# A change to a kernel

A Trainium2 kernel in raw Bass. Each change is traced through the code before it is run; then its result is given, and at the end why.

## The inputs

The reference program's inputs, by name, type and shape:

~~~text
x: float32 [16, 256, 256]
ctx_768: float32 [16, 120, 192]
mask_BxS_bf1: bool [16, 256]
mask_BxS2_bf1: bool [16, 120]
L0_xattn_Wq: float32 [256, 512]
L0_xattn_Wk: float32 [192, 512]
L0_xattn_Wv: float32 [192, 512]
L0_xattn_Wo: float32 [512, 256]
L0_xattn_bo: float32 [256]
L0_ffn_weight: float32 [256, 256]
L0_ffn_bias: float32 [256]
L1_xattn_w_q: float32 [256, 256]
L1_xattn_b_q: float32 [256]
L1_xattn_w_k: float32 [192, 256]
L1_xattn_b_k: float32 [256]
L1_xattn_w_v: float32 [192, 256]
L1_xattn_b_v: float32 [256]
L1_xattn_w_o: float32 [256, 256]
L1_xattn_b_o: float32 [256]
L1_ffn_gate_w: float32 [16, 256]
L1_ffn_expert_w: float32 [16, 256, 256]
L1_ffn_expert_b: float32 [16, 256]
L2_xattn_Wq: float32 [256, 1024]
L2_xattn_Wk: float32 [192, 1024]
L2_xattn_Wv: float32 [192, 1024]
L2_xattn_Wout: float32 [1024, 256]
L2_xattn_bout: float32 [256]
L2_ffn_ternary_weight: int32 [256, 256]
L2_ffn_bias: float32 [256]
L2_ffn_act_scale: float32 []
L3_xattn_Wq: float32 [256, 128]
L3_xattn_Wk: float32 [192, 128]
L3_xattn_Wv: float32 [192, 256]
L3_xattn_W_film_in: float32 [256, 512]
L3_xattn_b_film_in: float32 [512]
L3_xattn_W_film_out: float32 [256, 512]
L3_xattn_b_film_out: float32 [512]
L3_xattn_g_norm_in: float32 [256]
L3_xattn_b_norm_in: float32 [256]
L3_xattn_g_norm_out: float32 [256]
L3_xattn_b_norm_out: float32 [256]
L3_xattn_g_ffn: float32 [256]
L3_xattn_b_ffn: float32 [256]
L3_xattn_W1: float32 [256, 1024]
L3_xattn_b1: float32 [1024]
L3_xattn_W2: float32 [1024, 256]
L3_xattn_b2: float32 [256]
L3_xattn_log_dt: float32 [256]
L3_xattn_A_re: float32 [256, 64]
L3_xattn_A_im: float32 [256, 64]
L3_xattn_C_re: float32 [256, 64]
L3_xattn_C_im: float32 [256, 64]
L3_xattn_D_skip: float32 [256]
L3_xattn_mod_gate: float32 []
L3_ffn_Wr: float32 [8, 256]
L3_ffn_Wqkv: float32 [8, 256, 384]
L3_ffn_Wo: float32 [8, 128, 256]
~~~

## The kernel

This version passes the check below. Parts that the changes do not touch are left out, as marked.

~~~python
from contextlib import ExitStack
import numpy as np
import concourse.bass as bass
from concourse import mybir
F32 = mybir.dt.float32
BF16 = mybir.dt.bfloat16
F32R = mybir.dt.float32r
I32 = mybir.dt.int32
U32 = mybir.dt.uint32
U8 = mybir.dt.uint8
ALU = mybir.AluOpType
ACT = mybir.ActivationFunctionType
AX = mybir.AxisListType
P = 128
B, S, D = 16, 256, 256
NCTX, DC = 120, 192
LANES = S // P
TILES = B * LANES
DK = D // P
CP = DC // 2
# ... lines 21 to 24 left out
        self.sem, self.base = sem, 0
    def count(self, n):
        return self.base + n + 1
class Chain:
    def __init__(self, eng, sem):
        self.eng, self.sem, self.n = eng, sem, 0
    def restart(self):
        if self.n:
            self.eng.sem_clear(self.sem)
        self.n = 0
    def restart_always(self):
        self.eng.sem_clear(self.sem)
        self.n = 0
    def link(self, instruction):
        self.n += 1
        instruction.then_inc(self.sem, 1)
        self.eng.wait_ge(self.sem, self.n)
def program(nc, io, out, stages):
    with ExitStack() as ctx:
        whole = Whole(nc, io, ctx)
        load_x(nc, whole)
        held, held_for_one = ctx.enter_context(ExitStack()), ctx.enter_context(ExitStack())
        for lifetime, stage in stages:
# ... lines 48 to 59 left out
class Whole:
    def __init__(self, nc, io, ctx):
        self.nc, self.io = nc, io
        self.x_res = ctx.enter_context(nc.sbuf_tensor("x_res", [P, TILES + 1, D], F32))
        self.ident = ctx.enter_context(nc.sbuf_tensor("ident", [P, P], F32))
        self.ident16 = ctx.enter_context(nc.sbuf_tensor("ident16", [P, P], BF16))
        self.ones = ctx.enter_context(nc.sbuf_tensor("ones", [P, P], F32))
# ... lines 67 to 71 left out
        self.psum = ctx.enter_context(nc.psum_tensor("psum", [P, 8, 512], F32))
        self.counters = {}
        self.held = {}
        self.ctx = ctx
        self.chains = {e: ctx.enter_context(nc.semaphore(f"{e}_chain")) for e in ("dve", "pool", "act")}
    def counter(self, name):
        if name not in self.counters:
            self.counters[name] = Counter(self.ctx.enter_context(self.nc.semaphore(name)))
        return self.counters[name]
    def lane(self, s):
        return self.psum[:, 4 * s:4 * s + 4, :]
    def advance(self, **events):
        for name, n in events.items():
            self.counters[name].base += n
# ... lines 86 to 88 left out
def load_x(nc, w):
    loaded = w.counter("inputs_loaded")
    for name in LOOKED_BACK:
        w.counter(name).base = HEAD_START
    with nc.Block() as block:
        @block.sync
        def _(sp):
            for name in LOOKED_BACK:
                sp.sem_inc(w.counter(name).sem, HEAD_START)
            x_tiles = w.io["x"].rearrange("b (l p) d -> p (b l) d", p=P)
            step = TILES // 4
            for c in range(4):
                sp.dma_start(w.x_res[:, c * step:(c + 1) * step, :],
                             x_tiles[:, c * step:(c + 1) * step, :]).then_inc(loaded.sem, 16)
            sp.dma_start(w.ident[:, :], w.io["ident"]).then_inc(loaded.sem, 16)
            sp.wait_ge(loaded.sem, 16 * 5)
        @block.vector
        def _(dve):
            dve.memset(w.ones[:, :], 1.0)
            dve.memset(w.x_res[:, TILES, :], 0.0)
            dve.memset(w.neg_half[:, :], -0.5)
            dve.memset(w.eps[:, :], LN_EPS)
            dve.wait_ge(loaded.sem, 16 * 5)
            dve.tensor_copy(w.ident16[:, :], w.ident[:, :])
    loaded.base += 16 * 5
def store_x(nc, w, out):
    stored = w.counter("output_stored")
    with nc.Block() as block:
        @block.sync
        def _(sp):
            out_tiles = out.rearrange("b (l p) d -> p (b l) d", p=P)
            step = TILES // 4
            for c in range(4):
                sp.dma_start(out_tiles[:, c * step:(c + 1) * step, :],
                             w.x_res[:, c * step:(c + 1) * step, :]).then_inc(stored.sem, 16)
            sp.wait_ge(stored.sem, 16 * 4)
def layernorm_stats(dve, w, chain, u, s):
    chain.link(dve.bn_stats(w.stats[:, s, :], w.x_res[:, u, :]))
    dve.bn_aggr(w.mean_var[:, s, :], w.stats[:, s, :]).then_inc(w.counter("stats_ready").sem, 1)
def layernorm_rstd(pool, w, chain, u, s):
    pool.wait_ge(w.counter("stats_ready").sem, w.counter("stats_ready").count(u))
    chain.link(pool.tensor_tensor(w.rstd[:, s:s + 1], w.mean_var[:, s, 1:2], w.eps[:, 0:1], ALU.add))
    pool.tensor_tensor(w.rstd[:, s:s + 1], w.rstd[:, s:s + 1], w.neg_half[:, 0:1],
                       ALU.pow).then_inc(w.counter("rstd_ready").sem, 1)
def layernorm_apply(dve, w, xn, u, s):
    dve.wait_ge(w.counter("rstd_ready").sem, w.counter("rstd_ready").count(u))
    return dve.tensor_scalar(xn, w.x_res[:, u, :], w.mean_var[:, s, 0:1], w.rstd[:, s:s + 1],
                             ALU.subtract, ALU.mult)
def transpose_tile(pe, w, xn, bank, ident):
# ... lines 138 to 143 stand in the diff
    parts = inner // P
    per = P // pad
    scale = float(dim) ** -0.5
    def prefetch(nc, w, ctx):
        io = w.io
        def sb(name, shape, dt=F32):
            return ctx.enter_context(nc.sbuf_tensor(f"{tag}_{name}", shape, dt))
        wq = sb("wq", [P, DK, inner])
        wk = sb("wk", [CP, 2, inner])
        wv = sb("wv", [CP, 2, inner])
        wo = sb("wo", [P, parts, D])
        bo = sb("bo", [2, D])
        ctx_t = sb("ctx_t", [CP, 2, B, NCTX])
        bq = sb("bq", [P, parts])
        bk = sb("bk", [P, parts])
        bv = sb("bv", [2, inner])
        padded = pad != dim
        biased = q_b is not None
        cleared = w.counter("weights_cleared")
        loaded = w.counter(f"{tag}_weights_loaded")
        loads = []
        if padded:
            for k in range(DK):
                loads.append((wq[:, k, :].rearrange("p (h e) -> p h e", e=pad)[:, :, 0:dim],
                              io[q_w][k * P:(k + 1) * P, :].rearrange("p (h e) -> p h e", e=dim)))
            for k in range(2):
                for dst, src in ((wk, io[k_w]), (wv, io[v_w])):
                    loads.append((dst[:, k, :].rearrange("p (h e) -> p h e", e=pad)[:, :, 0:dim],
                                  src[k * CP:(k + 1) * CP, :].rearrange("p (h e) -> p h e", e=dim)))
            for r in range(per):
                loads.append((wo[r * pad:r * pad + dim, :, :],
                              io[o_w].rearrange("(k r e) n -> r e k n", r=per, e=dim)[r]))
        else:
            loads.append((wq[:, :, :], io[q_w].rearrange("(k p) n -> p k n", p=P)))
            loads.append((wk[:, :, :], io[k_w].rearrange("(k p) n -> p k n", p=CP)))
            loads.append((wv[:, :, :], io[v_w].rearrange("(k p) n -> p k n", p=CP)))
            loads.append((wo[:, :, :], io[o_w].rearrange("(k p) n -> p k n", p=P)))
# ... lines 181 to 190 left out
        with nc.allow_non_contiguous_dma(reason="padded weights"), nc.Block() as block:
            @block.sync
            def _(sp):
                if padded:
                    sp.wait_ge(cleared.sem, cleared.count(0))
                for dst, src in loads:
                    sp.dma_start(dst, src).then_inc(loaded.sem, 16)
            @block.gpsimd
            def _(pool):
                if padded:
                    for t in (wq, wk, wv, wo):
                        pool.memset(t[:, :, :], 0.0)
                    for t in (bq, bk):
                        pool.memset(t[:, :], 0.0)
                    pool.memset(bv[:, :], 0.0).then_inc(cleared.sem, 1)
        if padded:
            cleared.base += 1
        w.held[tag] = (wq, wk, wv, wo, bo, ctx_t, bq, bk, bv, 16 * len(loads))
    def stage(nc, w, ctx):
        def sb(name, shape, dt=F32):
            return ctx.enter_context(nc.sbuf_tensor(f"{tag}_{name}", shape, dt))
        wq, wk, wv, wo, bo, ctx_t, bq, bk, bv, all_loaded = w.held[tag]
        loaded = w.counter(f"{tag}_weights_loaded")
        biased = q_b is not None
        bo_high = sb("bo_high", [2, D], F32R)
        bo_parts = sb("bo_parts", [2, D], F32R)
        bv_high = sb("bv_high", [2, inner], F32R)
        bv_parts = sb("bv_parts", [2, inner], F32R)
        is_low = sb("is_low", [2, 1])
        ones_r = sb("ones_r", [2, P], F32R)
        ctx_b = sb("ctx_b", [CP, 2, NCTX])
        k_t = sb("k_t", [P, parts, NCTX])
        v = sb("v", [NCTX, inner])
        xn = sb("xn", [P, LANES, D])
        xn_t = sb("xn_t", [P, DK, P])
        q_t = sb("q_t", [P, parts, P])
        top = sb("top", [P, per, parts])
        total = sb("total", [P, per, parts])
        prob = sb("prob", [P, LANES, per, parts, NCTX])
        prob_t = sb("prob_t", [NCTX, per, parts, P])
        attn_t = sb("attn_t", [P, parts, P])
        sig = w.counter
        ctx_copied, k_psum, k_ready, v_psum, v_ready = (
            sig(n) for n in ("ctx_copied", "k_psum", "k_ready", "v_psum", "v_ready"))
        xn_ready, xn_t_psum, xn_t_ready = sig("xn_ready"), sig("xn_t_psum"), sig("xn_t_ready")
        q_psum, q_ready = sig("q_psum"), sig("q_ready")
        scores_psum, shifted, exped = sig("scores_psum"), sig("shifted"), sig("exped")
        normalised, rows_split = sig("normalised"), sig("rows_split")
        prob_t_psum, prob_t_ready = sig("prob_t_psum"), sig("prob_t_ready")
        attn_psum, attn_ready = sig("attn_psum"), sig("attn_ready")
        out_psum, x_updated = sig("out_psum"), sig("x_updated")
        scores = w.psum[:, 0:per, 0:parts * NCTX].rearrange("p r (k j) -> p r k j", j=NCTX)
        softmax_is_long = per > 2
        def turns(eng, turn):
            def some(t):
                return lambda ahead: 0 <= t + ahead < TILES
# ... lines 247 to 253 left out
        with nc.Block() as block:
            @block.gpsimd
            def _(pool):
                chain = Chain(pool, w.chains["pool"])
                pool.wait_ge(loaded.sem, all_loaded)
                def turn(t, s, batch, exists):
# ... lines 260 to 263 left out
                    if s == 0 and exists(2):
                        if exists(0):
                            pool.wait_ge(v_psum.sem, v_psum.count(batch))
                        pool.tensor_copy(ctx_b[:, :, :], ctx_t[:, :, batch + 1, :]).then_inc(ctx_copied.sem, 1)
# ... lines 268 to 270 left out
            def _(dve):
                chain = Chain(dve, w.chains["dve"])
                dve.wait_ge(loaded.sem, all_loaded)
# ... lines 274 to 279 left out
                dve.engine_nop().then_inc(rows_split.sem, 1)
                def keep_queries(u):
                    dve.wait_ge(q_psum.sem, q_psum.count(u))
# ... lines 283 to 289 left out
                def turn(t, s, batch, exists):
# ... lines 291 to 293 left out
                    all_keys = [P, per, parts, NCTX]
# ... lines 295 to 322 left out
            def _(act):
                act.wait_ge(loaded.sem, all_loaded)
                def turn(t, s, batch, exists):
# ... lines 326 to 339 left out
                    if exists(1):
                        act.wait_ge(shifted.sem, shifted.count(t + 1))
                        act.activation(prob[:, 1 - s, :, :, :], prob[:, 1 - s, :, :, :], ACT.Exp,
                                       scale=scale).then_inc(exped.sem, 1)
# ... lines 344 to 354 left out
            def _(pe):
                pe.wait_ge(loaded.sem, all_loaded)
                pe.wait_ge(rows_split.sem, rows_split.count(0))
                def turn(t, s, batch, exists):
                    if exists(1):
# ... lines 360 to 364 left out
                        for r in range(per):
                            for k in range(parts):
                                rows = slice(r * pad, (r + 1) * pad)
# ... lines 368 to 425 left out
        w.advance(rows_split=1, **{name: TILES for name in (
            "stats_ready", "rstd_ready", "xn_ready", "xn_t_psum", "xn_t_ready", "q_psum", "q_ready",
            "scores_psum", "shifted", "exped", "normalised", "attn_psum", "attn_ready", "out_psum",
            "x_updated")})
        w.advance(prob_t_psum=TILES * per, prob_t_ready=TILES * per)
    return prefetch, stage
def quantised_stage(tag, prepare):
    per_token = tag == "int8"
    def stage(nc, w, ctx):
        io = w.io
        def sb(name, shape, dt=F32):
            return ctx.enter_context(nc.sbuf_tensor(f"{tag}_{name}", shape, dt))
# ... lines 438 to 441 left out
        xn = sb("xn", [P, LANES, D])
# ... lines 443 to 448 left out
        sig = w.counter
        xn_ready, xn_t_psum, xn_t_ready = sig("xn_ready"), sig("xn_t_psum"), sig("xn_t_ready")
        out_psum, x_updated, x_biased = sig("out_psum"), sig("x_updated"), sig("x_biased")
        def turns(eng, turn):
            def some(t):
                return lambda ahead: 0 <= t + ahead < TILES
# ... lines 455 to 516 left out
            def _(act):
                def turn(t, s, exists):
                    if exists(1):
                        act.wait_ge(xn_t_psum.sem, xn_t_psum.count(t + 1))
                        act.activation(x_qt[:, 1 - s, :, :], w.lane(1 - s)[:, 0, 0:P].bitcast(BF16)
                                       .rearrange("p (k t) -> p k t", t=P), ACT.Copy).then_inc(xn_t_ready.sem, 1)
                turns(act, turn)
# ... lines 524 to 543 left out
    weight = sb("weight", [P, DK, D])
# ... lines 545 to 548 left out
    loaded, quantised, turned = w.counter("weights_loaded"), w.counter("w_quantised"), w.counter("w_turned")
    all_loaded = loaded.base + 32
    with nc.Block() as block:
        @block.sync
        def _(sp):
            sp.dma_start(weight[:, :, :], w.io["L0_ffn_weight"].rearrange("(m p) n -> p m n", p=P)
                         ).then_inc(loaded.sem, 16)
            sp.dma_start(bias[:, :], w.io["L0_ffn_bias"].partition_broadcast(P)).then_inc(loaded.sem, 16)
            sp.wait_ge(loaded.sem, all_loaded)
# ... lines 558 to 590 left out
    loaded.base = all_loaded
    w.advance(w_quantised=1, w_turned=1)
def prepare_ternary(nc, w, sb, w_t, w_scale, bias):
    weight = sb("weight", [P, DK, D], I32)
    loaded = w.counter("weights_loaded")
    all_loaded = loaded.base + 48
    with nc.Block() as block:
        @block.sync
        def _(sp):
            sp.dma_start(weight[:, :, :], w.io["ternary_t"].rearrange("(k p) n -> p k n", p=P)
                         ).then_inc(loaded.sem, 16)
            sp.dma_start(bias[:, :], w.io["L2_ffn_bias"].partition_broadcast(P)).then_inc(loaded.sem, 16)
            sp.dma_start(w_scale[:, 0:1], w.io["act_scale"].partition_broadcast(P)).then_inc(loaded.sem, 16)
            sp.wait_ge(loaded.sem, all_loaded)
        @block.vector
        def _(dve):
            chain = Chain(dve, w.chains["dve"])
            dve.wait_ge(loaded.sem, all_loaded)
            chain.link(dve.tensor_scalar(w_scale[:, 0:1], w_scale[:, 0:1], 1e-5, None, ALU.max))
            chain.link(dve.reciprocal(w_scale[:, 1:2], w_scale[:, 0:1]))
            chain.link(dve.tensor_scalar(w_t[:, :, :], weight[:, :, :], -1.0, None, ALU.add))
            chain.restart()
    loaded.base = all_loaded
EXPERTS = 16
PAIRS = EXPERTS // 2
CUTS = 4
EC = EXPERTS // CUTS
def place_experts(nc, w, ctx):
    w.held["experts"] = ctx.enter_context(nc.sbuf_tensor("moe_we", [P, DK, EXPERTS, D], F32))
# ... lines 620 to 623 left out
        def _(sp):
            for c in range(CUTS):
                for k in range(DK):
                    sp.dma_start(we[:, k, c * EC:(c + 1) * EC, :],
                                 w.io["expert_t"][k * P:(k + 1) * P, c * EC:(c + 1) * EC, :]
                                 ).then_inc(w.counter(f"cut{c}_loaded").sem, 16)
def experts_stage(nc, w, ctx):
    io = w.io
    def sb(name, shape, dt=F32):
        return ctx.enter_context(nc.sbuf_tensor(f"moe_{name}", shape, dt))
# ... lines 634 to 640 left out
    ones_r = sb("ones_r", [P, P], F32R)
    is_low = sb("is_low", [2, 1])
    iota = sb("iota", [P, EXPERTS])
    xn = sb("xn", [P, LANES, D])
    xn_t = sb("xn_t", [P, LANES, DK, P])
    xn_high = sb("xn_high", [P, LANES, DK, P], F32R)
    xn_low = sb("xn_low", [P, LANES, DK, P], F32R)
    top = sb("top", [P, LANES])
    e = sb("e", [P, LANES, EXPERTS])
    total = sb("total", [P, LANES])
# ... lines 651 to 654 left out
    weight = sb("weight", [P, LANES, EXPERTS])
    RING = 3
    gated = sb("gated", [P, RING, 2, D])
    sig = w.counter
    loaded = sig("weights_loaded")
# ... lines 660 to 663 left out
    xn_ready, xn_t_psum, xn_t_ready = sig("xn_ready"), sig("xn_t_psum"), sig("xn_t_ready")
    parts_ready = sig("xn_parts_ready")
    gate_psum, shifted, exped = sig("scores_psum"), sig("shifted"), sig("exped")
# ... lines 667 to 671 left out
        def _(sp):
            sp.dma_start(gate[:, :, :], io["gate_t"].rearrange("(k p) e -> p k e", p=P)).then_inc(loaded.sem, 16)
            sp.dma_start(iota[:, :], io["iota"][0:EXPERTS].partition_broadcast(P)).then_inc(loaded.sem, 16)
            for row in range(2):
                sp.dma_start(be[row:row + 1, :, :], io["L1_ffn_expert_b"].rearrange("(a e) n -> a e n", a=1)
                             ).then_inc(loaded.sem, 16)
# ... lines 678 to 831 left out
    loaded.base = few_loaded
# ... lines 833 to 835 left out
    w.advance(expert_psum=TILES * PAIRS, gated_ready=TILES * PAIRS, gated_used=TILES * PAIRS,
              we_high_ready=CUTS, we_low_ready=CUTS, expert_bias_ready=1, expert_bias_cleared=1)
def global_attention_stage(nc, w, ctx):
    heads, dim = 8, 128
    scale = 1.5 * float(dim) ** -0.5
    chunk = 4 * NCTX
    chunks = B // 4
    KEYS = B * NCTX
    KT = KEYS // P
    QT = 4
    QW = QT * P
# ... lines 847 to 851 left out
    io = w.io
    def sb(name, shape, dt=F32):
        return ctx.enter_context(nc.sbuf_tensor(f"global_{name}", shape, dt))
    ctx_t = sb("ctx_t", [CP, 2, KEYS])
    xn = sb("xn", [P, LANES, D])
    xn_t = sb("xn_t", [P, DK, TILES * P])
    bout = sb("bout", [P, D])
    wk = sb("wk", [CP, 2, dim])
    wv = sb("wv", [CP, 2, dim])
    wq = sb("wq", [P, DK, dim])
    wo = sb("wo", [P, D])
# ... lines 863 to 865 left out
    prob = sb("prob", [P, 2, QT, KEYS])
    part_sum = sb("part_sum", [P, 2, QT, chunks])
    inverse = sb("inverse", [P, 2, QT])
    top = sb("top", [P, chunks])
    bias = sb("bias", [P, 2])
    prob_t_high, prob_t_low = (sb(n, [P, RING, QW], F32R) for n in ("prob_t_high", "prob_t_low"))
    attn_t = sb("attn_t", [P, QW])
    sig = w.counter
    loaded, bout_loaded = sig("weights_loaded"), sig("bout_loaded")
    kv_loaded, wq_loaded, wo_loaded = sig("kv_weights_loaded"), sig("wq_loaded"), sig("wo_loaded")
    xn_ready, xn_t_psum, xn_t_ready = sig("xn_ready"), sig("xn_t_psum"), sig("xn_t_ready")
    k_psum, k_high_ready, k_ready = sig("k_psum"), sig("k_high_ready"), sig("k_ready")
    v_psum, v_high_ready, v_ready = sig("v_psum"), sig("v_high_ready"), sig("v_ready")
    q_psum, q_high_ready, q_ready = sig("q_psum"), sig("q_high_ready"), sig("q_ready")
    scores_psum, bias_ready, exped = sig("scores_psum"), sig("shifted"), sig("exped")
    prob_t_psum, high_ready, low_ready = sig("prob_t_psum"), sig("prob_t_high_ready"), sig("prob_t_low_ready")
    attn_psum, attn_ready = sig("attn_psum"), sig("attn_ready")
    out_psum, x_updated = sig("out_psum"), sig("x_updated")
    def over_tiles(eng, turn):
        def some(t):
            return lambda ahead: 0 <= t + ahead < TILES
# ... lines 887 to 895 left out
        def _(sp):
            sp.dma_start(bout[:, :], io["L2_xattn_bout"].partition_broadcast(P)).then_inc(bout_loaded.sem, 16)
            sp.dma_start(ctx_t[:, :, :], io["ctx_t"].rearrange("(k p) b j -> p k (b j)", p=CP)
                         ).then_inc(loaded.sem, 16)
# ... lines 900 to 903 left out
            def turn(t, s, exists):
                if s == 0:
                    chain.restart_always()
                if exists(2):
                    layernorm_rstd(pool, w, chain, t + 2, s)
                if exists(1):
                    pool.wait_ge(xn_ready.sem, xn_ready.count(t + 1))
                    pool.tensor_tensor(w.x_res[:, t + 1, :], w.x_res[:, t + 1, :], bout[:, :], ALU.add)
# ... lines 912 to 916 left out
            def turn(t, s, exists):
                if s == 0:
                    chain.restart_always()
                if exists(2):
                    layernorm_stats(dve, w, chain, t + 2, s)
                if exists(1):
                    if exists(-1):
                        dve.wait_ge(xn_t_psum.sem, xn_t_psum.count(t - 1))
                    layernorm_apply(dve, w, xn[:, 1 - s, :], t + 1, 1 - s).then_inc(xn_ready.sem, 1)
# ... lines 926 to 928 left out
        def _(act):
            def turn(t, s, exists):
                if exists(1):
                    act.wait_ge(xn_t_psum.sem, xn_t_psum.count(t + 1))
                    act.activation(xn_t[:, :, bass.ds((t + 1) * P, P)], w.lane(1 - s)[:, 0, 0:D]
                                   .rearrange("p (k t) -> p k t", t=P), ACT.Copy).then_inc(xn_t_ready.sem, 1)
            over_tiles(act, turn)
        @block.tensor
        def _(pe):
            def turn(t, s, exists):
                if exists(1):
                    if exists(-1):
                        pe.wait_ge(xn_t_ready.sem, xn_t_ready.count(t - 1))
                    pe.wait_ge(xn_ready.sem, xn_ready.count(t + 1))
                    transpose_tile(pe, w, xn[:, 1 - s, :], w.lane(1 - s)[:, 0, :],
                                   w.ident[:, :]).then_inc(xn_t_psum.sem, 1)
            over_tiles(pe, turn)
# ... lines 946 to 1149 left out
            def turn(n, par, k):
                for j in range(QT):
                    last = pe.transpose(w.psum[:, 4 + k % 2, j * P:(j + 1) * P],
                                        prob[:, par, j, k * P:(k + 1) * P], w.ident[:, :])
                last.then_inc(prob_t_psum.sem, 1)
# ... lines 1155 to 1245 left out
    w.advance(shifted=heads * TILES, scores_psum=heads * TILES * chunks, exped=heads * TILES * chunks)
    w.advance(**{name: heads * QUADS * KT for name in ("prob_t_psum", "prob_t_high_ready", "prob_t_low_ready")})
    w.advance(out_psum=heads * QUADS * 2, x_updated=heads * QUADS * 2)
N_STATE = 64
SEQ_A, SEQ_B = 16, 16
FREQ = 2 * S
# ... lines 1252 to 1255 left out
def spectral_kernel(nc, w, ctx):
    io = w.io
# ... lines 1258 to 1260 left out
    sig = w.counter
    loaded, gathered = sig("weights_loaded"), sig("lags_gathered")
# ... lines 1263 to 1265 left out
    with ExitStack() as once, nc.Block() as block:
        def sb(name, shape):
            return once.enter_context(nc.sbuf_tensor(f"ssm_{name}", shape, F32))
# ... lines 1269 to 1271 left out
        r, turn, tan, cos, sin, half = (sb(n, [P, D]) for n in ("r", "turn", "tan", "cos", "sin", "half"))
# ... lines 1273 to 1281 left out
        all_loaded = loaded.base + 16 * n_loads
# ... lines 1283 to 1406 left out
    loaded.base = all_loaded
    gathered.base += 16 * GROUP * B_PARTS
    w.advance(ssm_dve=5, ssm_act=10, states_made=1, lag_psum=1, lag_copied=B_PARTS, spectra_psum=1)
    return by_cos, by_sin, by_last
def selective_stage(nc, w, ctx):
    heads, dim, top_k = 4, 32, 32
# ... lines 1413 to 1415 left out
    scale = float(dim) ** -0.5
    io = w.io
    by_cos, by_sin, by_last = spectral_kernel(nc, w, ctx)
    def sb(name, shape, dt=F32):
        return ctx.enter_context(nc.sbuf_tensor(f"sel_{name}", shape, dt))
    wq = sb("wq", [P, DK, heads * dim])
    wk = sb("wk", [CP, 2, heads * dim])
    wv = sb("wv", [CP, 2, D])
# ... lines 1424 to 1427 left out
    is_low = sb("is_low", [2, 1])
    ones_r = sb("ones_r", [2, P], F32R)
    rows = {n: sb(n, [P, D]) for n in ("g_norm_in", "b_norm_in", "g_ffn", "b_ffn", "g_norm_out", "b_norm_out",
                                       "b2", "D_skip")}
# ... lines 1432 to 1441 left out
    ctx_t = sb("ctx_t", [CP, 2, B, NCTX])
    ctx_b = sb("ctx_b", [CP, 2, NCTX])
    k_t = sb("k_t", [P, NCTX])
    v = sb("v", [NCTX, D])
    xl_t = sb("xl_t", [P, DK, LANES, P])
    q_t = sb("q_t", [P, LANES, P])
    score = sb("score", [P, heads, LANES, NCTX])
    rest = sb("rest", [P, heads, LANES, NCTX])
    top = sb("top", [P, heads, LANES])
    best = sb("best", [P, heads, LANES, 8])
    total = sb("total", [P, heads, LANES])
# ... lines 1453 to 1469 left out
    sig = w.counter
    loaded = sig("weights_loaded")
# ... lines 1472 to 1490 left out
    all_loaded = loaded.base + 16 * len(loads)
# ... lines 1492 to 1518 left out
        _, mean_var, r = norms[half]
# ... lines 1520 to 1522 left out
    with nc.allow_non_contiguous_dma(reason="biases by partition"), nc.Block() as block:
        @block.sync
        def _(sp):
            for dst, src in loads:
                sp.dma_start(dst, src).then_inc(loaded.sem, 16)
            for dst, src in late_loads:
                sp.dma_start(dst, src).then_inc(late_loaded.sem, 16)
# ... lines 1530 to 1537 left out
                    pool.tensor_copy(ctx_b[:, :, :], ctx_t[:, :, i, :]).then_inc(c_["ctx_copied"].sem, 1)
# ... lines 1539 to 1626 left out
                        "p (l t) -> p l t", t=P)).then_inc(c_["q_ready"].sem, 1)
# ... lines 1628 to 1705 left out
                    dve.tensor_tensor(tiles, tiles, y[:, :, :], ALU.add).then_inc(c_["x_updated"].sem, 1)
# ... lines 1707 to 1722 left out
                    last.then_inc(c_["exped"].sem, 1)
# ... lines 1724 to 1778 left out
                    last.then_inc(c_["q_psum"].sem, 1)
# ... lines 1780 to 1858 left out
def chosen_attention_stage(nc, w, ctx):
# ... lines 1860 to 1862 left out
    GROUPS = 2
    io = w.io
    N = B * slots
    def sb(name, shape, dt=F32):
        return ctx.enter_context(nc.sbuf_tensor(f"cho_{name}", shape, dt))
# ... lines 1868 to 1884 left out
    xn_t = sb("xn_t", [P, LANES, DK, P])
# ... lines 1886 to 1897 left out
    all_loaded = loaded.base + 16 * len(loads)
    xn_ready, xn_t_psum, xn_t_ready = sig("xn_ready"), sig("xn_t_psum"), sig("xn_t_ready")
    gate_psum, exped = sig("scores_psum"), sig("exped")
# ... lines 1901 to 1903 left out
        def _(sp):
            sp.dma_start(wr[:, :, :], io["wr_t"].rearrange("(k p) e -> p k e", p=P)).then_inc(wr_loaded.sem, 16)
            for dst, src in loads:
                sp.dma_start(dst, src).then_inc(loaded.sem, 16)
# ... lines 1908 to 2008 left out
        def _(pool):
            def turn(i, par, has_next):
                pool.wait_ge(gather_psum.sem, gather_psum.count(i - 2))
                pool.tensor_copy(xn_b[:, par, :, :], xn_all[:, bass.ds(i * LANES, LANES), :]
                                 ).then_inc(xn_kept.sem, 1)
            over_pairs(pool, turn)
# ... lines 2015 to 2022 left out
            def turn(i, par, has_next):
                if has_next:
                    dve.wait_ge(gather_psum.sem, gather_psum.count(i - 1))
                    one_hot(i + 1, 1 - par)
                dve.wait_ge(gather_psum.sem, gather_psum.count(i))
                for k in range(DK):
                    dve.tensor_copy(gathered[:, k, :, i, :], w.psum[:, 4 * par + k, 0:D]
                                    .rearrange("p (e j) -> p e j", j=slots)).then_inc(gather_kept.sem, 1)
# ... lines 2031 to 2033 left out
        def _(act):
            def turn(i, par, has_next):
                act.wait_ge(gather_psum.sem, gather_psum.count(i))
                for c in range(2):
                    act.activation(rope[:, c, :, i, :], w.psum[:, 4 * par + 2 + c, 0:D]
                                   .rearrange("p (e j) -> p e j", j=slots), ACT.Copy).then_inc(rope_kept.sem, 1)
            over_pairs(act, turn)
# ... lines 2041 to 2056 left out
    with nc.Block() as block:
# ... lines 2058 to 2085 left out
        def _(dve):
            chain = Chain(dve, w.chains["dve"])
            chain.restart_always()
            for e in range(experts):
# ... lines 2090 to 2100 left out
                dve.engine_nop().then_inc(qkv_kept.sem, 1)
# ... lines 2102 to 2106 left out
    top = sb("top", [P, GROUPS])
    total = sb("total", [P, GROUPS])
# ... lines 2109 to 2112 left out
    q_staged, v_staged, scores_psum, shifted = (sig(n) for n in ("q_staged", "v_staged", "scores_psum", "shifted"))
    normalised, prob_t_psum, prob_t_ready = (sig(n) for n in ("normalised", "prob_t_psum", "prob_t_ready"))
    attn_psum, attn_ready, put_psum, put_ready = (sig(n) for n in ("attn_psum", "attn_ready", "put_psum",
                                                                  "put_ready"))
    hot_t_psum, hot_t_ready, out_psum, x_updated = (sig(n) for n in ("hot_t_psum", "hot_t_ready", "out_psum",
# ... lines 2118 to 2123 left out
    with nc.Block() as block:
        @block.gpsimd
        def _(pool):
            def turn(i, now, nxt):
                if nxt:
                    if now:
                        pool.wait_ge(scores_psum.sem, scores_psum.count(i))
                    pool.tensor_copy(q_b[:, :, :], gathered[:, 0, :, i + 1, :]).then_inc(q_staged.sem, 1)
                    if now:
                        pool.wait_ge(prob_t_psum.sem, prob_t_psum.count(i))
                    pool.tensor_copy(v_b[:, :, :], v_all[:, :, i + 1, :]).then_inc(v_staged.sem, 1)
            over_batches(pool, turn)
        @block.vector
        def _(dve):
            chain = Chain(dve, w.chains["dve"])
            def turn(i, now, nxt):
                chain.restart_always()
                if now:
                    dve.wait_ge(prob_t_psum.sem, prob_t_psum.count(i))
                    dve.tensor_copy(turned_all[:, :, :, :], w.psum[:, 1, :].rearrange(
                        "p (g c t) -> p g c t", g=GROUPS, t=P)).then_inc(prob_t_ready.sem, 1)
                if nxt:
                    in_group = [P, GROUPS, P]
                    dve.wait_ge(scores_psum.sem, scores_psum.count(i + 1))
# ... lines 2148 to 2150 left out
                    dve.tensor_tensor(masked[:, :, :], masked[:, :, :],
                                      top[:, :].unsqueeze(2).to_broadcast(in_group),
                                      ALU.subtract).then_inc(shifted.sem, 1)
# ... lines 2154 to 2162 left out
                    dve.wait_ge(exped.sem, exped.count(i + 1))
                    chain.link(dve.reciprocal(total[:, :], total[:, :]))
                    dve.tensor_tensor(masked[:, :, :], masked[:, :, :],
                                      total[:, :].unsqueeze(2).to_broadcast(in_group),
                                      ALU.mult).then_inc(normalised.sem, 1)
                if now:
                    dve.wait_ge(out_psum.sem, out_psum.count(i))
                    tiles = w.x_res[:, bass.ds(i * LANES, LANES), :]
                    dve.tensor_tensor(tiles, tiles, w.psum[:, 5, :].rearrange("p (l d) -> p l d", d=D),
                                      ALU.add).then_inc(x_updated.sem, 1)
# ... lines 2173 to 2175 left out
        def _(act):
            def turn(i, now, nxt):
                if now:
                    act.wait_ge(hot_t_psum.sem, hot_t_psum.count(i))
                    act.activation(hot_t[:, :, :], w.psum[:, 2, :].rearrange("p (g s) -> p g s", g=GROUPS),
                                   ACT.Copy).then_inc(hot_t_ready.sem, 1)
                    act.wait_ge(attn_psum.sem, attn_psum.count(i))
                    act.activation(attn[:, :, :], w.psum[:, 3, 0:GROUPS * P].rearrange("p (g t) -> p g t", t=P),
                                   ACT.Copy).then_inc(attn_ready.sem, 1)
                if nxt:
                    act.wait_ge(shifted.sem, shifted.count(i + 1))
# ... lines 2187 to 2189 left out
                    last.then_inc(exped.sem, 1)
                if now:
                    act.wait_ge(put_psum.sem, put_psum.count(i))
                    act.activation(put[:, :, :], w.psum[:, 4, :].rearrange("p (g d) -> p g d", d=D),
                                   ACT.Copy).then_inc(put_ready.sem, 1)
            over_batches(act, turn)
        @block.tensor
        def _(pe):
            def turn(i, now, nxt):
                groups = [(g, slice(g * HALF, (g + 1) * HALF)) for g in range(GROUPS)]
                if now:
                    pe.wait_ge(normalised.sem, normalised.count(i))
                    pe.wait_ge(v_staged.sem, v_staged.count(i))
                    for g, es in groups:
                        pe.transpose(w.psum[:, 1, 2 * g * P:(2 * g + 1) * P], masked[:, g, :], w.ident[:, :])
                        last = pe.transpose(w.psum[:, 1, (2 * g + 1) * P:(2 * g + 2) * P], v_b[:, es, :],
                                            w.ident[:, :])
                    last.then_inc(prob_t_psum.sem, 1)
                    pe.wait_ge(hot_ready.sem, hot_ready.count(i))
                    for g, es in groups:
                        for s in range(LANES):
                            at = (g * LANES + s) * P
                            last = pe.transpose(w.psum[:, 2, at:at + P], hot[:, s, es, :], w.ident[:, :])
                    last.then_inc(hot_t_psum.sem, 1)
                if nxt:
                    pe.wait_ge(q_staged.sem, q_staged.count(i + 1))
                    for g, es in groups:
                        last = pe.matmul(w.psum[:, 0, g * P:(g + 1) * P], q_b[:, es, :],
                                         gathered[:, 1, es, i + 1, :], start=True, stop=True)
                    last.then_inc(scores_psum.sem, 1)
                if now:
                    pe.wait_ge(prob_t_ready.sem, prob_t_ready.count(i))
                    for g, _ in groups:
                        last = pe.matmul(w.psum[:, 3, g * P:(g + 1) * P], turned_all[:, g, 1, :],
                                         turned_all[:, g, 0, :], start=True, stop=True)
                    last.then_inc(attn_psum.sem, 1)
                    pe.wait_ge(attn_ready.sem, attn_ready.count(i))
                    for g, _ in groups:
                        for x in range(HALF):
                            rows = slice(x * slots, (x + 1) * slots)
                            last = pe.matmul(w.psum[rows, 4, g * D:(g + 1) * D], attn[:, g, rows],
                                             wo[:, g * HALF + x, :], start=True, stop=True)
                    last.then_inc(put_psum.sem, 1)
                    pe.wait_ge(put_ready.sem, put_ready.count(i))
                    pe.wait_ge(hot_t_ready.sem, hot_t_ready.count(i))
                    pe.wait_ge(x_updated.sem, x_updated.count(i - 1))
                    for s in range(LANES):
                        for g, _ in groups:
                            last = pe.matmul(w.psum[:, 5, s * D:(s + 1) * D], hot_t[:, g, s * P:(s + 1) * P],
                                             put[:, g, :], start=(g == 0), stop=(g == GROUPS - 1))
                    last.then_inc(out_psum.sem, 1)
            over_batches(pe, turn)
    w.advance(**{name: B for name in (
# ... lines 2243 to 2250 stand in the diff
def first_stage(nc, w, ctx):
    load_self0(nc, w, ctx)
    self0(nc, w, ctx)
STAGES = [
    ("compute", first_stage),
    ("hold", place_experts),
    ("hold for one stage", load_self1),
    ("compute", quantised_stage("int8", prepare_int8)),
    ("hold", load_experts),
    ("last of one stage", self1),
    ("last of all", experts_stage),
    ("compute", global_attention_stage),
    ("compute", quantised_stage("ternary", prepare_ternary)),
    ("compute", selective_stage),
    ("compute", chosen_attention_stage),
]
def shape_tables():
    turn = 2.0 * np.pi / FREQ
    f = np.arange(S)
    t = np.arange(S)
    cos = np.cos(turn * np.outer(t, f))
    sin = np.sin(turn * np.outer(t, f))
    last = np.cos(np.pi * t)
    with_last = sin.copy()
    with_last[:, 0] = last
    weight = np.where(f == 0, 1.0, 2.0) / FREQ
# ... lines 2277 to 2335 left out
~~~

## The check

Each version is built for the chip and then run in the instruction-level simulator with its race detector on. The run must end, and the outputs must be finite and agree with the reference within bounds. A version can fail by a data race, a semaphore race, a deadlock, NaN or inf, wrong values, a read of memory that it has not written, or a refusal by the build. The simulator fills memory that was never written with NaN and refuses most reads of bytes that still belong to an earlier tile.

## Change 1, to the kernel above

~~~diff
--- before.py
+++ after.py
@@ -138,6 +138,247 @@
     for k in range(DK):
         last = pe.transpose(bank[:, k * P:(k + 1) * P], xn[:, k * P:(k + 1) * P], ident)
     return last
+def wide_heads_stage(tag, q_w, k_w, v_w, o_w, o_b):
+    heads, dim = 8, 64
+    inner = heads * dim
+    parts = inner // P
+    per = P // dim
+    scale = float(dim) ** -0.5
+    def prefetch(nc, w, ctx):
+        io = w.io
+        def sb(name, shape, dt=F32):
+            return ctx.enter_context(nc.sbuf_tensor(f"{tag}_{name}", shape, dt))
+        wq = sb("wq", [P, DK, inner])
+        wk = sb("wk", [CP, 2, inner])
+        wv = sb("wv", [CP, 2, inner])
+        wo = sb("wo", [P, parts, D])
+        bo = sb("bo", [2, D])
+        ctx_t = sb("ctx_t", [CP, 2, B, NCTX])
+        loaded = w.counter(f"{tag}_weights_loaded")
+        with nc.allow_non_contiguous_dma(reason="rows of a weight for each part"), nc.Block() as block:
+            @block.sync
+            def _(sp):
+                sp.dma_start(wq[:, :, :], io[q_w].rearrange("(k p) n -> p k n", p=P)).then_inc(loaded.sem, 16)
+                sp.dma_start(wk[:, :, :], io[k_w].rearrange("(k p) n -> p k n", p=CP)).then_inc(loaded.sem, 16)
+                sp.dma_start(wv[:, :, :], io[v_w].rearrange("(k p) n -> p k n", p=CP)).then_inc(loaded.sem, 16)
+                sp.dma_start(wo[:, :, :], io[o_w].rearrange("(k p) n -> p k n", p=P)).then_inc(loaded.sem, 16)
+                sp.dma_start(bo[:, :], io[o_b].partition_broadcast(2)).then_inc(loaded.sem, 16)
+                sp.dma_start(ctx_t[:, :, :, :],
+                             io["ctx_t"].rearrange("(k p) b j -> p k b j", p=CP)).then_inc(loaded.sem, 16)
+        w.held[tag] = (wq, wk, wv, wo, bo, ctx_t, 16 * 6)
+    def stage(nc, w, ctx):
+        def sb(name, shape, dt=F32):
+            return ctx.enter_context(nc.sbuf_tensor(f"{tag}_{name}", shape, dt))
+        wq, wk, wv, wo, bo, ctx_t, all_loaded = w.held[tag]
+        loaded = w.counter(f"{tag}_weights_loaded")
+        bo_high = sb("bo_high", [2, D], F32R)
+        bo_parts = sb("bo_parts", [P, D], F32R)
+        is_low = sb("is_low", [2, 1])
+        ones_r = sb("ones_r", [P, P], F32R)
+        ctx_b = sb("ctx_b", [CP, 2, NCTX])
+        k_t = sb("k_t", [P, parts, NCTX])
+        v = sb("v", [NCTX, inner])
+        xn = sb("xn", [P, LANES, D])
+        xn_t = sb("xn_t", [P, DK, P])
+        q_t = sb("q_t", [P, parts, P])
+        top = sb("top", [P, per, parts])
+        total = sb("total", [P, per, parts])
+        prob = sb("prob", [P, LANES, per, parts, NCTX])
+        prob_t = sb("prob_t", [NCTX, per, parts, P])
+        attn_t = sb("attn_t", [P, parts, P])
+        sig = w.counter
+        ctx_copied, k_psum, k_ready, v_psum, v_ready = (
+            sig(n) for n in ("ctx_copied", "k_psum", "k_ready", "v_psum", "v_ready"))
+        xn_ready, xn_t_psum, xn_t_ready = sig("xn_ready"), sig("xn_t_psum"), sig("xn_t_ready")
+        q_psum, q_ready = sig("q_psum"), sig("q_ready")
+        scores_psum, shifted, exped = sig("scores_psum"), sig("shifted"), sig("exped")
+        normalised, rows_split = sig("normalised"), sig("rows_split")
+        prob_t_psum, prob_t_ready = sig("prob_t_psum"), sig("prob_t_ready")
+        attn_psum, attn_ready = sig("attn_psum"), sig("attn_ready")
+        out_psum, x_updated = sig("out_psum"), sig("x_updated")
+        scores = w.psum[:, 0:per, 0:parts * NCTX].rearrange("p r (k j) -> p r k j", j=NCTX)
+        v_bank, k_bank, prob_t_banks, attn_bank, out_bank = 2, 3, (4, 5), 4, 5
+        xn_t_bank, q_bank = 6, 7
+        def turns(eng, turn):
+            def some(t):
+                return lambda ahead: 0 <= t + ahead < TILES
+            for t in range(-3, 0):
+                turn(t, t % LANES, t // LANES, some(t))
+            with eng.Fori(0, B - 2) as i:
+                for s in range(LANES):
+                    turn(i * LANES + s, s, i, lambda ahead: True)
+            for t in range(TILES - 4, TILES):
+                turn(t, t % LANES, t // LANES, some(t))
+        with nc.Block() as block:
+            @block.gpsimd
+            def _(pool):
+                chain = Chain(pool, w.chains["pool"])
+                pool.wait_ge(loaded.sem, all_loaded)
+                def turn(t, s, batch, exists):
+                    if s == 0:
+                        chain.restart_always()
+                    if exists(3):
+                        layernorm_rstd(pool, w, chain, t + 3, 1 - s)
+                    if s == 0 and exists(2):
+                        if exists(0):
+                            pool.wait_ge(v_psum.sem, v_psum.count(batch))
+                        pool.tensor_copy(ctx_b[:, :, :], ctx_t[:, :, batch + 1, :]).then_inc(ctx_copied.sem, 1)
+                turns(pool, turn)
+                chain.restart_always()
+            @block.vector
+            def _(dve):
+                chain = Chain(dve, w.chains["dve"])
+                dve.wait_ge(loaded.sem, all_loaded)
+                dve.tensor_scalar(is_low[:, :], w.ident[0:2, 1:2], -1.0, None, ALU.mult)
+                dve.memset(bo_parts[:, :].bitcast(F32), 0.0)
+                chain.link(dve.tensor_copy(ones_r[:, :], w.ones[:, :]))
+                chain.link(dve.tensor_copy(bo_high[:, :], bo[:, :]))
+                chain.link(dve.scalar_tensor_tensor(bo_parts[0:2, :], bo_high[:, :].bitcast(F32), is_low[:, :],
+                                                    bo[:, :], ALU.mult, ALU.add))
+                dve.engine_nop().then_inc(rows_split.sem, 1)
+                def turn(t, s, batch, exists):
+                    if s == 0:
+                        chain.restart_always()
+                    p = 1 - s
+                    all_keys = [P, per, parts, NCTX]
+                    if exists(1):
+                        dve.wait_ge(scores_psum.sem, scores_psum.count(t + 1))
+                        chain.link(dve.tensor_reduce(top[:, :, :], scores, AX.X, ALU.max))
+                        dve.tensor_tensor(prob[:, p, :, :, :], scores,
+                                          top[:, :, :].unsqueeze(3).to_broadcast(all_keys),
+                                          ALU.subtract).then_inc(shifted.sem, 1)
+                    if exists(3):
+                        layernorm_stats(dve, w, chain, t + 3, p)
+                    if exists(1):
+                        dve.wait_ge(exped.sem, exped.count(t + 1))
+                        chain.link(dve.tensor_reduce(total[:, :, :], prob[:, p, :, :, :], AX.X, ALU.add))
+                        chain.link(dve.reciprocal(total[:, :, :], total[:, :, :]))
+                        dve.tensor_tensor(prob[:, p, :, :, :], prob[:, p, :, :, :],
+                                          total[:, :, :].unsqueeze(3).to_broadcast(all_keys),
+                                          ALU.mult).then_inc(normalised.sem, 1)
+                    if exists(3):
+                        layernorm_apply(dve, w, xn[:, p, :], t + 3, p).then_inc(xn_ready.sem, 1)
+                    if exists(0):
+                        dve.wait_ge(out_psum.sem, out_psum.count(t))
+                        dve.tensor_tensor(w.x_res[:, t, :], w.psum[:, out_bank, 0:D], w.x_res[:, t, :],
+                                          ALU.add).then_inc(x_updated.sem, 1)
+                turns(dve, turn)
+                chain.restart_always()
+            @block.scalar
+            def _(act):
+                act.wait_ge(loaded.sem, all_loaded)
+                def turn(t, s, batch, exists):
+                    if exists(0):
+                        for r in range(per):
+                            act.wait_ge(prob_t_psum.sem, prob_t_psum.count(t * per + r))
+                            act.activation(prob_t[:, r, :, :], w.psum[0:NCTX, prob_t_banks[r], 0:parts * P]
+                                           .rearrange("p (k t) -> p k t", t=P),
+                                           ACT.Copy).then_inc(prob_t_ready.sem, 1)
+                    if exists(2):
+                        act.wait_ge(xn_t_psum.sem, xn_t_psum.count(t + 2))
+                        act.activation(xn_t[:, :, :],
+                                       w.psum[:, xn_t_bank, 0:D].rearrange("p (k t) -> p k t", t=P),
+                                       ACT.Copy).then_inc(xn_t_ready.sem, 1)
+                    if exists(1):
+                        act.wait_ge(shifted.sem, shifted.count(t + 1))
+                        act.activation(prob[:, 1 - s, :, :, :], prob[:, 1 - s, :, :, :], ACT.Exp,
+                                       scale=scale).then_inc(exped.sem, 1)
+                    if exists(0):
+                        act.wait_ge(attn_psum.sem, attn_psum.count(t))
+                        act.activation(attn_t[:, :, :],
+                                       w.psum[:, attn_bank, 0:parts * P].rearrange("p (k t) -> p k t", t=P),
+                                       ACT.Copy).then_inc(attn_ready.sem, 1)
+                    if exists(2):
+                        act.wait_ge(q_psum.sem, q_psum.count(t + 2))
+                        act.activation(q_t[:, :, :],
+                                       w.psum[:, q_bank, 0:parts * P].rearrange("p (k t) -> p k t", t=P),
+                                       ACT.Copy).then_inc(q_ready.sem, 1)
+                    if s == 0 and exists(2):
+                        act.wait_ge(k_psum.sem, k_psum.count(batch + 1))
+                        act.activation(k_t[:, :, :], w.psum[:, k_bank, 0:parts * NCTX]
+                                       .rearrange("p (k j) -> p k j", j=NCTX),
+                                       ACT.Copy).then_inc(k_ready.sem, 1)
+                    if s == 1 and exists(1):
+                        act.wait_ge(v_psum.sem, v_psum.count(batch + 1))
+                        act.activation(v[:, :], w.psum[0:NCTX, v_bank, 0:inner], ACT.Copy).then_inc(v_ready.sem, 1)
+                turns(act, turn)
+            @block.tensor
+            def _(pe):
+                pe.wait_ge(loaded.sem, all_loaded)
+                pe.wait_ge(rows_split.sem, rows_split.count(0))
+                def turn(t, s, batch, exists):
+                    if exists(1):
+                        if s == 1:
+                            pe.wait_ge(k_ready.sem, k_ready.count(batch + 1))
+                        pe.wait_ge(q_ready.sem, q_ready.count(t + 1))
+                        if exists(0):
+                            pe.wait_ge(shifted.sem, shifted.count(t))
+                        for k in range(parts):
+                            for r in range(per):
+                                rows = slice(r * dim, (r + 1) * dim)
+                                last = pe.matmul(w.psum[:, r, k * NCTX:(k + 1) * NCTX],
+                                                 q_t[rows, k, :], k_t[rows, k, :], start=True, stop=True)
+                        last.then_inc(scores_psum.sem, 1)
+                    if exists(0):
+                        pe.wait_ge(normalised.sem, normalised.count(t))
+                        for r in range(per):
+                            if r == 1 and exists(-1):
+                                pe.wait_ge(x_updated.sem, x_updated.count(t - 1))
+                            for k in range(parts):
+                                last = pe.transpose(w.psum[0:NCTX, prob_t_banks[r], k * P:(k + 1) * P],
+                                                    prob[:, s, r, k, :], w.ident[:, :])
+                            last.then_inc(prob_t_psum.sem, 1)
+                    if exists(2):
+                        pe.wait_ge(xn_ready.sem, xn_ready.count(t + 2))
+                        transpose_tile(pe, w, xn[:, s, :], w.psum[:, xn_t_bank, :],
+                                       w.ident[:, :]).then_inc(xn_t_psum.sem, 1)
+                    if s == 0 and exists(2):
+                        pe.wait_ge(ctx_copied.sem, ctx_copied.count(batch + 1))
+                        for m in range(parts):
+                            for k in range(2):
+                                last = pe.matmul(w.psum[:, k_bank, m * NCTX:(m + 1) * NCTX],
+                                                 wk[:, k, m * P:(m + 1) * P], ctx_b[:, k, :],
+                                                 start=(k == 0), stop=(k == 1))
+                        last.then_inc(k_psum.sem, 1)
+                    if s == 1 and exists(1):
+                        for k in range(2):
+                            last = pe.matmul(w.psum[0:NCTX, v_bank, 0:inner], ctx_b[:, k, :], wv[:, k, :],
+                                             start=(k == 0), stop=(k == 1))
+                        last.then_inc(v_psum.sem, 1)
+                    if exists(0):
+                        if s == 0:
+                            pe.wait_ge(v_ready.sem, v_ready.count(batch))
+                        pe.wait_ge(prob_t_ready.sem, prob_t_ready.count(t * per + per - 1))
+                        for k in range(parts):
+                            for r in range(per):
+                                h = k * per + r
+                                last = pe.matmul(w.psum[r * dim:(r + 1) * dim, attn_bank, k * P:(k + 1) * P],
+                                                 v[:, h * dim:(h + 1) * dim], prob_t[:, r, k, :],
+                                                 start=True, stop=True)
+                        last.then_inc(attn_psum.sem, 1)
+                    if exists(2):
+                        pe.wait_ge(xn_t_ready.sem, xn_t_ready.count(t + 2))
+                        for m in range(parts):
+                            for k in range(DK):
+                                last = pe.matmul(w.psum[:, q_bank, m * P:(m + 1) * P],
+                                                 wq[:, k, m * P:(m + 1) * P], xn_t[:, k, :],
+                                                 start=(k == 0), stop=(k == DK - 1))
+                        last.then_inc(q_psum.sem, 1)
+                    if exists(0):
+                        pe.wait_ge(attn_ready.sem, attn_ready.count(t))
+                        pe.matmul(w.psum[:, out_bank, 0:D], ones_r[:, :], bo_parts[:, :], start=True, stop=False)
+                        for k in range(parts):
+                            last = pe.matmul(w.psum[:, out_bank, 0:D], attn_t[:, k, :], wo[:, k, :],
+                                             start=False, stop=(k == parts - 1))
+                        last.then_inc(out_psum.sem, 1)
+                turns(pe, turn)
+        w.advance(**{name: B for name in ("ctx_copied", "k_psum", "k_ready", "v_psum", "v_ready")})
+        w.advance(rows_split=1, **{name: TILES for name in (
+            "stats_ready", "rstd_ready", "xn_ready", "xn_t_psum", "xn_t_ready", "q_psum", "q_ready",
+            "scores_psum", "shifted", "exped", "normalised", "attn_psum", "attn_ready", "out_psum",
+            "x_updated")})
+        w.advance(prob_t_psum=TILES * per, prob_t_ready=TILES * per)
+    return prefetch, stage
 def attention_stage(tag, heads, dim, q_w, k_w, v_w, o_w, o_b, q_b=None, k_b=None, v_b=None):
     pad = max(dim, 32)
     inner = heads * pad
@@ -2243,8 +2484,8 @@
         "q_staged", "v_staged", "scores_psum", "shifted", "exped", "normalised", "prob_t_psum", "prob_t_ready",
         "attn_psum", "attn_ready", "put_psum", "put_ready", "hot_ready", "hot_t_psum", "hot_t_ready", "out_psum",
         "x_updated")})
-load_self0, self0 = attention_stage("self0", 8, 64, "L0_xattn_Wq", "L0_xattn_Wk", "L0_xattn_Wv", "L0_xattn_Wo",
-                                    "L0_xattn_bo")
+load_self0, self0 = wide_heads_stage("self0", "L0_xattn_Wq", "L0_xattn_Wk", "L0_xattn_Wv", "L0_xattn_Wo",
+                                     "L0_xattn_bo")
 load_self1, self1 = attention_stage("self1", 16, 16, "L1_xattn_w_q", "L1_xattn_w_k", "L1_xattn_w_v",
                                     "L1_xattn_w_o", "L1_xattn_b_o", "L1_xattn_b_q", "L1_xattn_b_k",
                                     "L1_xattn_b_v")
~~~

### Trace

1. The hunks, in order.
- Hunk 1 adds `wide_heads_stage`: a prefetch (`wq wk wv wo bo ctx_t`, six DMAs on `self0_weights_loaded`) and a stage with five engine streams. Its banks are scores 0-1, v 2, k 3, prob_t 4 and 5, attn 4, out 5, xn_t 6, q 7. `ones_r` is [P, P] and `bo_parts` is [P, D], cleared by a memset.
- Hunk 2 binds `load_self0, self0` to it. `self1` keeps `attention_stage`.

2. Prefetch. heads=8, dim=64, so inner=512, parts=4, per=2. Six loads each add 16, and `all_loaded` is `16 * 6` = 96. Pool, DVE, ACT and PE all wait for 96, so partial counts from several DMAs cannot satisfy it. Shapes: `wo` takes 512 = 4*128 rows, `wk` takes 192 = 2*96 rows. `held` packs seven items and the stage unpacks seven.

3. Loop coverage. `turns` runs t=-3..-1, then `Fori(0, 14)` gives t=0..27, then 28..31. With TILES=32 every t appears once. Python `%` gives s=1,0,1 and batch=-2,-1,-1 for the prologue. In the loop `exists` is always True: t+3 reaches 30, and t-1 is -1 at t=0, so `x_updated.count(-1)` is base+0, which an unadvanced count meets.

4. Bias preamble. Is the memset of `bo_parts` ordered before the partial overwrite? After it come two `chain.link` copies, each with a wait, then `scalar_tensor_tensor(bo_parts[0:2, :] ...)`. The Trainium skill describes VectorE's queue as strict FIFO and the next op as starting after the pipe drains, warning that a directly following reader can still be stale without a wait or an intervening op. Here two ops and two waits intervene, for `is_low` as well. The third link waits before `engine_nop` adds to `rows_split`, on which PE waits. Values: `is_low` = -ident[0:2, 1] = (0, -1), so row 0 is rounded bo and row 1 is bo - high. Rows 2..127 are zero, so K=128 against ones gives bo, with no NaN from unwritten rows.

5. Operand legality. `bo_parts[:, :].bitcast(F32)` is a float32 memset into a tensor that a float32r matmul reads. Could the build demand a rounded producer? Zero is exact in either form; the Trainium skill does not say whether a check exists. No printed line shows a refusal, so this remains a small unresolved risk. The DVE operations on `scores` take one PSUM input each; all offsets are element-aligned.

6. Scores, banks 0 and 1. The matmuls alternate r=0 and r=1, row tiles at partitions 0 and 64. The skill's PSUM page states that different row tiles may not hit one bank at once. The output is `w.psum[:, r, ...]`, so each row tile has its own bank; 4*120=480 columns fit in 512. Turn t overwrites tile t's scores after `shifted(t)`, which follows both DVE reads.

7. Banks 4 and 5, shared.
- Bank 4: transposes r=0 at turn t follow `attn_ready(t-1)`, waited in turn t-1. Attn matmuls wait for `prob_t_ready.count(t * per + 1)`, so ACT has finished both copies. The attn outputs use column tiles 0:64 and 64:128, each matmul with `start=True, stop=True` and K=120, so no open group loses its bits.
- Bank 5: before r=1, PE waits for `x_updated(t-1)`, so DVE has read the previous out. The out matmuls follow `prob_t_ready` of r=1. At t=0 `count(-1)` is trivially met and nothing was there before.
- The out group opens with the bias `start=True`, then four accumulating matmuls, all K=128, so no second row tile enters bank 5.

8. Other banks.
- v, bank 2: PE writes batch 0 at t=-1, batch 1 at t=1, after `v_ready(0)` at t=0; last at t=29, batch 15.
- k, bank 3: batch 0 at t=-2; batch 1 at t=0, after `k_ready(0)` at t=-1.
- xn_t, bank 6: turn t follows `xn_t_ready(t+1)`, waited in turn t-1.
- q, bank 7: `q_ready(t+1)` is waited earlier in turn t.

9. Does ACT overwrite `v` while tile t still reads it? At s=1 PE issues v matmuls for batch+1 before the attn matmuls of tile t, so `v_psum` alone would not protect it. ACT, however, waits for `attn_psum(t)` earlier in the same turn, before `act.activation(v[:, :]`. That line orders the write after the last read of the old batch. At t=-1 there is no old batch.

10. The remaining SBUF reuse.
- `k_t` and `q_t` are written after `k_psum(batch+1)` and `q_psum(t+2)`, issued on PE after scores t+1. The skill says MATMULs complete in program order.
- `xn_t` and `prob_t` are rewritten after transposes that PE issues behind the earlier matmul readers; `attn_t` likewise after `attn_psum`.
- `xn[:, p]` for t+3 replaces tile t+1, transposed in turn t-1; DVE has waited for `scores_psum(t+1)`, later on PE. The same wait protects `prob[:, p]`, whose old tile t-1 was transposed in turn t-1.
- `ctx_b` for batch+1 waits for `v_psum(batch)`, behind the k matmuls.
- `rstd` and `mean_var` slots: Pool rewrites `rstd` only after `stats_ready(t+3)`, behind DVE's apply of t+1.

11. Chains. DVE's preamble reaches n=3; t=-3 has s=1, so there is no restart and its stats link waits for 4. t=-2 clears. Each link is waited at once, so a clear meets no pending increment. Loop iterations begin at s=0 with a clear, so the traced n values repeat correctly.

12. Deadlock. At t=-3 DVE and Pool make `xn` 0. At t=-2 PE transposes it, takes `ctx_copied(0)`, makes k and q; ACT returns them. At t=-1 PE scores tile 0, DVE shifts, ACT exps, DVE normalises, PE and ACT finish v for batch 0. At t=0 PE scores tile 1, transposes prob 0, ACT copies; DVE applies `xn` 3 before waiting for `out_psum(0)`. ACT's exp of 1 needs only DVE's first part; then attn and out follow. At t=31 only the `exists(0)` parts remain. No wait looks to a later turn.

13. Bookkeeping. Per-batch names advance by 16, per-tile names by 32, `prob_t` names by 64, `rows_split` by 1, matching the increments. Space: [P, D] costs the same per-partition bytes as [2, D], and the omitted q/k/v bias tiles save some.

14. Forecast: nothing found fails. The riskiest new access is the ACT write of `v` ahead of tile t's attn readers, closed by the `attn_psum` wait; the shared bank 5 is closed by `x_updated.count(t - 1)`. The residual doubt is the float32 memset behind a float32r operand.

Verdict before the run: it passes the check (chance of passing: 84 in 100).

### Result

The version passed the check. It also gave the right result on a Trainium2 chip.

## Why change 1 passed

A near version failed with a data race:

~~~text
PsumBankConflict: PSUM bank conflict (core 0): PE WRITE(psum) and the earlier DVE READ(psum) both use PSUM bank 6, partitions 0-31, and nothing orders them: the earlier instruction is DVE instruction #34 and engine PE is only synchronized with DVE instructions through #33.
Prior Instruction I-251 : DVE TensorTensor out=[dt.float32@x_res_set:R[DVE_tmp_256][[8448, 128], [1, 256]]] in=[dt.float32@psum_set+3328:[[4096, 128], [1, 256]], dt.float32@x_res_set:R[DVE_tmp_256][[8448, 128], [1, 256]]] op=AluOpType.add  update:S[x_updated]++1
[cut]
~~~

From that version to this one (the hunks that bear on the fault; one other is left out):

~~~diff
--- before.py
+++ after.py
@@ -198,6 +198,6 @@
         out_psum, x_updated = sig("out_psum"), sig("x_updated")
         scores = w.psum[:, 0:per, 0:parts * NCTX].rearrange("p r (k j) -> p r k j", j=NCTX)
-        v_bank, k_bank, prob_t_banks, attn_bank = 2, 3, (4, 5), 4
-        small_bank, q_bank = 6, 7
+        v_bank, k_bank, prob_t_banks, attn_bank, out_bank = 2, 3, (4, 5), 4, 5
+        xn_t_bank, q_bank = 6, 7
         def turns(eng, turn):
             def some(t):
@@ -261,5 +261,5 @@
                     if exists(0):
                         dve.wait_ge(out_psum.sem, out_psum.count(t))
-                        dve.tensor_tensor(w.x_res[:, t, :], w.psum[:, small_bank, D:2 * D], w.x_res[:, t, :],
+                        dve.tensor_tensor(w.x_res[:, t, :], w.psum[:, out_bank, 0:D], w.x_res[:, t, :],
                                           ALU.add).then_inc(x_updated.sem, 1)
                 turns(dve, turn)
@@ -323,4 +323,6 @@
                         pe.wait_ge(normalised.sem, normalised.count(t))
                         for r in range(per):
+                            if r == 1 and exists(-1):
+                                pe.wait_ge(x_updated.sem, x_updated.count(t - 1))
                             for k in range(parts):
                                 last = pe.transpose(w.psum[0:NCTX, prob_t_banks[r], k * P:(k + 1) * P],
@@ -329,5 +331,5 @@
                     if exists(2):
                         pe.wait_ge(xn_ready.sem, xn_ready.count(t + 2))
-                        transpose_tile(pe, w, xn[:, s, :], w.psum[:, small_bank, :],
+                        transpose_tile(pe, w, xn[:, s, :], w.psum[:, xn_t_bank, :],
                                        w.ident[:, :]).then_inc(xn_t_psum.sem, 1)
                     if s == 0 and exists(2):
@@ -365,10 +367,7 @@
                     if exists(0):
                         pe.wait_ge(attn_ready.sem, attn_ready.count(t))
-                        if exists(-1):
-                            pe.wait_ge(x_updated.sem, x_updated.count(t - 1))
-                        out_bank = w.psum[:, small_bank, D:2 * D]
-                        pe.matmul(out_bank, ones_r[:, :], bo_parts[:, :], start=True, stop=False)
+                        pe.matmul(w.psum[:, out_bank, 0:D], ones_r[:, :], bo_parts[:, :], start=True, stop=False)
                         for k in range(parts):
-                            last = pe.matmul(out_bank, attn_t[:, k, :], wo[:, k, :],
+                            last = pe.matmul(w.psum[:, out_bank, 0:D], attn_t[:, k, :], wo[:, k, :],
                                              start=False, stop=(k == parts - 1))
                         last.then_inc(out_psum.sem, 1)
~~~

The easiest place to break is a bank whose earlier reader is DVE's residual add, the last DVE instruction of a turn. `normalised(t)`, `xn_ready(t+2)` and `shifted(t)` are raised before the add of tile t-1, so they do not order PE after it; `x_updated` does.

The near version kept xn transposes in columns 0:D and the out product in `w.psum[:, small_bank, D:2 * D]` of bank 6. The message's DVE operand, `psum_set+3328`, is 6*512+256: that out read. PE waited for `x_updated.count(t - 1)` only before the out matmuls, after `transpose_tile` had already written bank 6. The PE writer is likely that transpose; the message names only the DVE instruction, #34, with PE synchronized through #33. Disjoint columns do not help: the message and the Trainium skill's PSUM page both count bank and 32-partition quadrant.

Here the transposes have `xn_t_bank` 6, which DVE never reads. The out product has bank 5, shared with the r=1 prob transposes, and `if r == 1 and exists(-1): pe.wait_ge(x_updated.sem, x_updated.count(t - 1))` stands before those writes. The new out matmuls follow `prob_t_ready.count(t * per + per - 1)`, after ACT's bank 5 read.

The trace in hindsight. The forecast was right. Step 7 decided it: it found that bank 5 is shared and closed it with the `x_updated` wait before r=1. Step 8 closed bank 6 through `xn_t_ready(t+1)`, and step 9 closed the early `v` write through `attn_psum(t)`. One count is false: step 1 gives the stage five engine streams, but its block has four (gpsimd, vector, scalar and tensor), and sync appears only in the prefetch; nothing in the forecast rests on it. Step 5 left open whether a float32 memset behind a float32r operand is refused; the pass settles that the build accepts it in this use, and the chip run gave the right result with it. Step 13 formed no space total; the build's acceptance settles it.

To carry over. When two products share a PSUM bank, check that PE waits for the other engine's last read before its first write to any column of that bank, not merely before the write to the same columns.
